# Gated bidirectional attention followed by a top-two mixture of experts

A Trainium2 kernel in Tile, and a series of changes to it. Each change is traced through the code, then its result is given.

The first part works through the token groups with attention products in PSUM and leaves queries and partial rows in the DRAM tiles `qT_d` and `r_d`. The router then goes through the 32 token tiles in steps: TensorE makes the logits, VectorE chooses two experts and places each token in a row, and GpSimd scatters the rows into `buf_d`. The last part loads each expert's 640 rows over the SP queue and multiplies them by the weights with a seven-product block scheme. Tracked reads and writes of tiles give the semaphores; `issue_after` adds issue order on one engine, the group `scatters` frees the scatters from each other, and manual dependencies tie expert 0's loads to them.

## The inputs

The reference program's inputs, by name, type and shape:

~~~text
x: float32 [1, 4096, 512]
ctx_1024: float32 [1, 3202, 512]
g_xattn: float32 [1]
g_ffn: float32 [1]
L0_xattn_w_sim: float32 [1536]
L0_xattn_b_sim: float32 [1]
L0_xattn_W_qv: float32 [2048, 512]
L0_xattn_b_qv: float32 [512]
L0_ffn_w_router: float32 [512, 8]
L0_ffn_b_router: float32 [8]
L0_ffn_w1: float32 [8, 512, 2048]
L0_ffn_b1: float32 [8, 2048]
L0_ffn_w2: float32 [8, 2048, 512]
L0_ffn_b2: float32 [8, 512]
~~~

## The kernel

This version passes the check below. Parts that the changes do not touch are left out, as marked.

~~~python
from contextlib import ExitStack
import concourse.bass as bass
from concourse import mybir, bass_isa
from concourse.masks import make_identity, make_upper_triangular
F32 = mybir.dt.float32
I32 = mybir.dt.int32
AF = mybir.ActivationFunctionType
ALU = mybir.AluOpType
AX = mybir.AxisListType
PSUM = bass.MemoryType.PSUM
DRAM = bass.MemoryType.DRAM
P = 128
EPS = 1e-5
EXP_FLOOR = -87.33654
def gated_layer(ctx, tc, x, x_t, ctxt, ctxt_t, ctxt_c, ctxt_r, g_xattn, g_ffn, w_sim, w_sim_r, b_sim, W_qv, W_qv_t, b_qv, b_qv_c, w_router, b_router, w1, b1, w2, b2, out):
    nc = tc.nc
    N, D = x.shape
    L = ctxt.shape[0]
    E, _, FF = w1.shape
    NT = N // P
    DC = D // P
    NF = FF // P
    CAP = max(1, int(1.25 * N / E))
    NST = CAP // P
    TG = 4 * P
    BW = D // 2 + E // 2
    B1 = D // 2 + E
    NG = N // TG
    assert NT * P == N and DC * P == D and NF * P == FF and NST * P == CAP and D == TG and L % 2 == 0 and NG * TG == N
    const = ctx.enter_context(tc.tile_pool(name="const", bufs=1))
    dram = ctx.enter_context(tc.tile_pool(name="dram", bufs=1, space=DRAM))
    ident = const.tile([P, P], F32, name="ident")
    make_identity(nc, ident)
    upper = const.tile([P, P], F32, name="upper")
    make_upper_triangular(nc, upper, val=1.0, diag=False)
    ones = const.tile([P, P], F32, name="ones")
    nc.vector.memset(ones, 1.0)
    neghalf = const.tile([P, 1], F32, name="neghalf")
    nc.gpsimd.memset(neghalf, -0.5)
    ws = const.tile([P, 3 * DC], F32, name="ws")
    NR = L % P
    wv = const.tile([P, 1 + NR, D], F32, name="wv")
    bsim = const.tile([P, 1], F32, name="bsim")
    gx = const.tile([P, 1], F32, name="gx")
    gf = const.tile([P, 1], F32, name="gf")
    bqv = const.tile([P, D], F32, name="bqv")
    tgx, tgf = gx, gf
    qT_d = [dram.tile([P, DC, TG], F32, name=f"qT_d{g}", tag=f"qT_d{g}") for g in range(NG)]
    r_d = [dram.tile([P, 2, BW], F32, name=f"r_d{t}", tag=f"r_d{t}") for t in range(NT)]
    R = D + 4
    buf_d = dram.tile([E * CAP, R], F32, name="buf_d", tag="buf_d")
    hz = const.tile([P, NG, DC + 1], F32, name="hz")
    lmax = const.tile([P, NG], F32, name="lmax")
    hc = const.tile([P, DC], F32, name="hc")
    wrc = const.tile([P, DC, E], F32, name="wrc")
    we = const.tile([P, 4, DC, E], F32, name="we")
    sd = const.tile([P, NT], F32, name="sd")
    def transposed(pool, src, name):
        ps = pool.tile([P, DC, P], F32, name=name, tag="tr")
        for c in range(DC):
            moved.append(nc.tensor.transpose(ps[:, c, :], src[:, c * P : (c + 1) * P], ident))
        return ps
    moved = []
    NJ = L // (2 * P)
    LH = NJ * P
    LC = 2 * LH
    JH = NJ // 2
    PAIRS = [[j, j + 1] for j in range(0, NJ, 2)]
    assert NJ % 4 == 0 and LC + P + NR == L and 0 < NR <= 2
    with ExitStack() as s1:
        ee = s1.enter_context(tc.tile_pool(name="ee", bufs=1))
        kv = s1.enter_context(tc.tile_pool(name="kv", bufs=1))
        st = s1.enter_context(tc.tile_pool(name="st", bufs=5))
        sb = s1.enter_context(tc.tile_pool(name="sb1", bufs=1))
        sm = s1.enter_context(tc.tile_pool(name="sm1", bufs=2))
        ps_m = s1.enter_context(tc.tile_pool(name="ps_m1", bufs=6, space=PSUM))
        ps_tr = s1.enter_context(tc.tile_pool(name="ps_tr", bufs=2, space=PSUM))
        tt, ts, stt = nc.vector.tensor_tensor, nc.vector.tensor_scalar, nc.vector.scalar_tensor_tensor
        kt_d = [dram.tile([P, 4, 2, P], F32, name=f"kt_d{j}", tag=f"kt_d{j}") for j in range(NJ)]
        kc_d = dram.tile([P, 4, 2, P], F32, name="kc_d", tag="kc_d")
        KSLOT = {"1": 0, "2": 1, "4": 2, "7": 3, "5": 4, "6": 5, "3": 6}
        vs_d = [dram.tile([P, 4, JH, 256], F32, name=f"vs_d{i}", tag=f"vs_d{i}") for i in range(2)]
        vd_d = dram.tile([P, 256], F32, name="vd_d", tag="vd_d")
        wt_d = dram.tile([P, 8, DC, BW], F32, name="wt_d", tag="wt_d")
        bcol = kv.tile([P, DC], F32, name="bcol")
        be = kv.tile([P, E], F32, name="be")
        E_t = []
        T_t = []
        def bank(name):
            return ps_m.tile([P, 2, 256], F32, name=name, tag="m")
        def diag_rows(dst, name, col):
            dg = sb.tile([P, 4, P], F32, name=f"dg{name}", tag="dg")
            tt(dg, ident.unsqueeze(1).to_broadcast([P, 4, P]), col.unsqueeze(2).to_broadcast([P, 4, P]), ALU.mult)
            return nc.tensor.matmul(dst, ones, dg.rearrange("p a b -> p (a b)"), start=True, stop=True)
        sw = kv.tile([P, 1 + NR], F32, name="sw")
        kr = kv.tile([P, NR], F32, name="kr")
        cr = kv.tile([P, DC, NR], F32, name="cr")
# ... lines 98 to 109 left out
        mr_d = [dram.tile([2, 4, P], F32, name=f"mr_d{g}", tag=f"mr_d{g}") for g in range(NG)]
        eb_d = [dram.tile([1 + NR, 4, P], F32, name=f"eb_d{g}", tag=f"eb_d{g}") for g in range(NG)]
        def row_of(d):
            return d.flatten().partition_broadcast(P)
        def times_rows(q, dst, name):
            for k in range(1 + NR):
                junk = sb.tile([P, 4, P], F32, name=f"jq{name}_{k}", tag="dg").rearrange("p a b -> p (a b)")
                stt(junk, q, 1.0, wv[:, k, :], ALU.mult, ALU.mult, accum_out=dst[:, k : k + 1])
        def in_turn(prev, ops):
            for op in ops:
                with tc.issue_after(prev.ins) if prev is not None else ExitStack():
                    prev = op()
            return prev
        def right_sums(g, qT, Qp, amid=()):
            B11, B12, B21, B22 = (Qp[:, r : r + 2, c : c + 256] for r in (0, 2) for c in (0, 256))
            T1, T2, T4 = (sb.tile([P, 2, 256], F32, name=f"q{k}_{g}", tag=f"qt{k}") for k in (1, 2, 4))
# ... lines 126 to 133 left out
        def stage_a_first():
            qT = sb.tile([P, DC, TG], F32, name="qT0", tag="qT", bufs=2)
            Qp = sb.tile([P, DC, TG], F32, name="Qp0", tag="Qp")
            junk = sm.tile([P, 1], F32, name="junk", tag="m1")
# ... lines 138 to 147 left out
            for t in range(4):
                q = sb.tile([P, D], F32, name=f"q{t}", tag="q" if t < 3 else "mb", bufs=3 if t < 3 else 1)
# ... lines 150 to 153 left out
            mv = sm.tile([P, 4, 2], F32, name="mv4_0", tag="mv4")
            ve = sm.tile([P, 4], F32, name="ve4_0", tag="ve4")
            rstd = sm.tile([P, 4], F32, name="rs4_0", tag="mm")
            last = pw = None
            for h in (0, 2):
                st_ = [sm.tile([P, 6], F32, name=f"st{t}", tag="st") for t in (h, h + 1)]
# ... lines 160 to 178 left out
            def queries(h, c):
                dst, a = (z[:, c, h * 256 : (h + 1) * 256] for z in (Qp, qT))
                w3, w2 = ws[:, 2 * DC + c : 2 * DC + c + 1], ws[:, DC + c : DC + c + 1]
                if h and c >= DC // 2:
                    return nc.scalar.activation(dst, a, AF.Identity, scale=w3, bias=w2)
                return ts(dst, a, w3, w2, ALU.mult, ALU.add)
# ... lines 185 to 187 left out
            S = [key_sums(kt) for kt in keys]
# ... lines 189 to 207 left out
        def left_rows(g, xw):
            tt(xw[:, :, 1:], xw[:, :, 1:], kr.unsqueeze(1).to_broadcast([P, 4, NR]), ALU.add)
            mr_ = sm.tile([P, 4], F32, name=f"mx{g}", tag="mxr")
            nc.vector.tensor_reduce(mr_, xw[:, :, 1:], AX.X, ALU.max)
            left[g] = xw, mr_
        def stage_a_rest(qs):
            w23 = sb.tile([P, 2, D], F32, name="w23", tag="vs", bufs=2)
            with tc.issue_after(queue[-1].ins):
                nc.sync.dma_start(w23.rearrange("p k d -> p (k d)"), w_sim_r[D:].partition_broadcast(P))
            for r in range(NR):
                junk = sb.tile([P, 4, P], F32, name=f"jk{r}", tag="dg").rearrange("p a b -> p (a b)")
# ... lines 219 to 221 left out
            xw = sm.tile([P, 4, 1 + NR], F32, name="xw0", tag="xw")
# ... lines 223 to 226 left out
            dg = sb.tile([P, 4, P], F32, name="dgb", tag="dg")
            for c in range(DC):
                ts(dg[:, c, :], ones, bcol[:, c : c + 1], None, ALU.mult)
            ps = ps_tr.tile([P, DC, P], F32, name="beps", tag="tr")[:, 0, :E]
# ... lines 231 to 233 left out
        def router_weights():
            parts = [[], [], [], []]
            a = sb.tile([P, DC, TG], F32, name="wq1", tag="hqT")
            parts[1].append((a, 0, D))
            a = sb.tile([P, 4, 2, BW], F32, name="wq2", tag="xr").rearrange("p a b c -> p (a b c)")[:, : DC * D]
            parts[2].append((a.rearrange("p (c f) -> p c f", c=DC), 0, D))
            for i, k in enumerate((2, 4)):
                parts[0].append((sb.tile([P, DC, 256], F32, name=f"wq0_{i}", tag=f"hs{k}"), i * 256, 256))
            for c in range(DC):
                t2 = ee.tile([P, 2, 256], F32, name=f"wq3_{c}", tag=f"T2{c}").rearrange("p a b -> p (a b)")
# ... lines 244 to 258 left out
            return products
        def behind(mm, products, n):
            for _ in range(n):
                with tc.issue_after(mm.ins):
                    mm = next(products, mm)
            return mm
        def stage_n(g):
            mv = sm.tile([P, 4, 2], F32, name=f"mv4_{g}", tag="mv4")
            xw = sm.tile([P, 4, 1 + NR], F32, name=f"xw{g}", tag="xw")
            mr = sm.tile([P, 2, 4], F32, name=f"mr{g}", tag="mr")
            mrb = sb.tile([P, 2, TG], F32, name=f"mrb{g}", tag="vc" if g > 1 else "hs1", bufs=2 if g > 1 else 1)
            for i in range(4):
                t = 4 * g + i
                q = sb.tile([P, D], F32, name=f"q{t}", tag="q", bufs=3)
                with tc.issue_after(queue[-1].ins):
                    nc.sync.dma_start(q, x[t * P : (t + 1) * P, :])
                st_ = sm.tile([P, 6], F32, name=f"st{t}", tag="st")
# ... lines 276 to 278 left out
            ve = sm.tile([P, 4], F32, name=f"ve4_{g}", tag="ve4")
# ... lines 280 to 286 left out
        def stage_w(g, mr, xw):
            shape = [P, 4, 1 + NR]
            ms = sm.tile(shape, F32, name=f"ms{g}", tag="ms")
# ... lines 290 to 293 left out
        def load_queries(g):
            qT = sb.tile([P, DC, TG], F32, name=f"qT{g}", tag="qT", bufs=2)
            with tc.issue_after(queue[-1].ins):
                nc.sync.dma_start(qT, x_t[:, :, g * TG : (g + 1) * TG])
            return qT
        def stage_a(g, qT, mrb, last, exp):
# ... lines 300 to 302 left out
            Qp = sb.tile([P, DC, TG], F32, name=f"Qp{g}", tag="Qp")
# ... lines 304 to 311 left out
        def load_raw(j):
            kt = st.tile([P, 7, 2, P], F32, name=f"ktb{j}", tag="st")
            with tc.issue_after(queue[-1].ins):
                queue.append(nc.sync.dma_start(kt[:, 0:4].rearrange("p a b w -> p (a b) w"), ctxt_t[:, j, :, :]))
            return kt
# ... lines 317 to 324 left out
        def build(j):
            kt = load_raw(j)
            with tc.issue_after(live["sums"].ins):
                for op in key_sums(kt):
                    op()
            return kt
        def build_rest():
            kc = st.tile([P, 4, 2, P], F32, name="kcb", tag="st")
            queue.append(nc.sync.dma_start(kc[:, 0:2].rearrange("p a b w -> p (a b) w"), ctxt_c))
            tt(kc[:, 2], kc[:, 0], kc[:, 1], ALU.add)
            nc.scalar.mul(kc[:, 3], kc[:, 0], -1.0)
            return kc
        def rows_of_pair(j):
            vc = st.tile([P, 2, D], F32, name=f"vc{j}", tag="st")
# ... lines 339 to 345 left out
        def left_sums(name, vc, dst):
            vs = sb.tile([P, 4, 256], F32, name=f"vs{name}", tag="vs", bufs=2)
            A11, A21, A12, A22 = (vc[:, h, c : c + 256] for h in range(2) for c in (0, 256))
            tt(vs[:, 0, :], A21, A22, ALU.add)
            tt(vs[:, 1, :], vs[:, 0, :], A11, ALU.subtract)
            tt(vs[:, 2, :], A11, A21, ALU.subtract)
            total = tt(vs[:, 3, :], A12, vs[:, 1, :], ALU.subtract)
            nc.scalar.dma_start(dst, vs)
            return total
        def build_values(j, vc):
            return left_sums(f"v{j}", vc, vs_d[j // JH][:, :, j % JH, :])
        def build_rest_values(vc):
            vd = sb.tile([P, 256], F32, name="vd", tag="vs", bufs=2)
            tt(vd, vc[:, :256], vc[:, 256:], ALU.subtract)
            nc.scalar.dma_start(vd_d, vd)
        def build_weights(c):
            vc = sb.tile([P, 2, 2, BW], F32, name=f"wc{c}", tag="vc", bufs=2)
# ... lines 363 to 371 left out
            wt = sb.tile([P, 4, BW], F32, name=f"wt{c}", tag="vs", bufs=2)
# ... lines 373 to 377 left out
        def load_keys(g, j):
            kt = st.tile([P, 7, 2, P], F32, name=f"kt{g}_{j}", tag="st")
            nc.sync.dma_start(kt[:, :3].rearrange("p a b w -> p (a b) w"), ctxt_t[:, j, :6, :])
            queue.append(nc.sync.dma_start(kt[:, 3:], kt_d[j]))
            return kt
        def load_rest(g):
            kc = st.tile([P, 4, 2, P], F32, name=f"kc{g}", tag="st")
            queue.append(nc.sync.dma_start(kc, kc_d))
            return kc
        def load_values(g, p, i, rest):
            vt = st.tile([P, JH + 1, 256], F32, name=f"vt{g}_{p}_{i}".replace(", ", "_"), tag="st")
# ... lines 389 to 399 left out
        def rest_of(c):
            return ctxt[LC : LC + P, c : c + 256]
        def chain(name, prod, done, first=False):
            def tmp(k):
                return sb.tile([P, 2, 256], F32, name=f"{k}{name}", tag=k)
# ... lines 405 to 433 left out
        def stage_s(g):
            B = live[g]["B"]
            M = sb.tile([P, 2, 2, 256], F32, name=f"M{g}", tag="M")
            E_t.clear()
            kts = live.pop("kts") if g == 0 else {}
            for jj, js in enumerate(PAIRS):
# ... lines 440 to 447 left out
                e = ee.tile([P, 2, 2, 2, 256], F32, name=f"E{g}_{jj}", tag=f"E{jj}")
# ... lines 449 to 493 left out
            ec = ee.tile([P, 2, 256], F32, name=f"Ec{g}", tag="Ec")
# ... lines 495 to 505 left out
            ps = ps_tr.tile([P, 4, P], F32, name=f"mps{g}", tag="tr")
# ... lines 507 to 510 left out
            mt = sm.tile([P, 4], F32, name=f"mt{g}", tag="mt")
            nc.vector.tensor_reduce(mt, ps, AX.X, ALU.max)
            tt(mt, mt, left[g][1], ALU.max)
            ps = ps_tr.tile([P, 4, P], F32, name=f"mbps{g}", tag="tr").rearrange("p a b -> p (a b)")
# ... lines 515 to 517 left out
            m = sm.tile([P, 4], F32, name=f"m{g}", tag="mm")
# ... lines 519 to 522 left out
            m1 = sm.tile([P, 1], F32, name=f"m1{g}", tag="m1")
            nc.vector.tensor_reduce(m1, m, AX.X, ALU.max)
            nc.gpsimd.partition_all_reduce(lmax[:, g : g + 1], m1, P, bass_isa.ReduceOp.max)
            nl = sm.tile([P, 1], F32, name=f"nl{g}", tag="nl")
            nc.gpsimd.tensor_scalar(nl, lmax[:, g : g + 1], -1.0, None, ALU.mult)
            live[g]["m"], live[g]["nl"] = m, nl
            mb = sb.tile([P, 2, 256], F32, name=f"mb{g}", tag="mb")
            nc.scalar.copy(mb.rearrange("p a b -> p (a b)"), ps)
            live[g]["mt"], live[g]["mb"] = mt, mb
        def stage_e(g, first):
# ... lines 533 to 544 left out
            def sums(lr, jj, SM):
                if jj:
                    tt(SM, E_t[0][:, lr] if jj == 1 else SM, E_t[jj][:, lr], ALU.add)
            def close(lr, SM):
                tt(SM[:, 0], SM[:, 0], SM[:, 1], ALU.add)
                tt(mb[:, lr, :], SM[:, 0, 0, :], SM[:, 0, 1, :], ALU.add)
                tt(mb[:, lr, :], mb[:, lr, :], ec[:, lr, :], ALU.add)
# ... lines 552 to 556 left out
            for lr in range(2):
                SM = sb.tile([P, 2, 2, 256], F32, name=f"SM{g}_{lr}", tag="M")
                for jj in range(n_jj + 1):
# ... lines 560 to 566 left out
                    if jj:
                        sums(lr, jj - 1, SM)
                        if lr and not first:
                            if jj == 1:
                                continue
                            for k in ([0, 1] if jj == 2 else [jj - 1]):
                                e = E_t[k]
                                t2 = ee.tile([P, 2, 256], F32, name=f"T2{g}_{k}", tag=f"T2{k}")
# ... lines 575 to 578 left out
        def stage_v(g, early, between):
            E, T = list(E_t), list(T_t)
            hqT = sb.tile([P, DC, TG], F32, name=f"hqT{g}", tag="hqT")
# ... lines 582 to 595 left out
            def rows_and_bias():
                xr = sb.tile([P, 4, 2, BW], F32, name=f"xr{g}", tag="xr")
# ... lines 598 to 646 left out
            else:
                def right(lr, h):
                    return lambda j: E[j // 2][:, lr, h, j % 2, :]
                def right_t(j):
                    return T[j // 2][:, j % 2, :]
                def one(name):
                    ps = bank(f"{name}v{g}")
                    return ps, [ps[:, b, :] for b in range(2)]
                def tmp(k):
                    return sb.tile([P, 2, 256], F32, name=f"{k}v{g}", tag=k)
                def out(i, j):
                    return hqT[:, 2 * i : 2 * i + 2, j * 256 : (j + 1) * 256]
# ... lines 659 to 689 left out
            def rest_rows():
# ... lines 691 to 694 left out
                ps = ps_tr.tile([P, 4, P], F32, name=f"rsps{g}", tag="tr")
# ... lines 696 to 699 left out
                ri = sm.tile([P, 4], F32, name=f"ri{g}", tag="ri")
# ... lines 701 to 708 left out
            def left_operand():
                A11, A21 = (hqT[:, :, c : c + 256] for c in (0, 256))
                A12, A22 = (v["qT"][:, :, c : c + 256] for c in (0, 256))
                S1, S2, S4 = (sb.tile([P, DC, 256], F32, name=f"hs{k}_{g}", tag=f"hs{k}") for k in (1, 2, 4))
# ... lines 713 to 723 left out
        def pooled(g):
            eb = sm.tile([P, 1 + NR, 4], F32, name=f"eb{g}", tag="eb")
# ... lines 726 to 728 left out
            ebb = sb.tile([P, TG], F32, name=f"ebb{g}", tag="ebb")
            nc.gpsimd.dma_start(ebb, row_of(eb_d[g][0]))
            if g == 0:
                prb = [
                    ee.tile([P, 2, 256], F32, name=f"prb{g}_{r}", tag=f"T2{4 + r}").rearrange("p a b -> p (a b)")
# ... lines 734 to 737 left out
            else:
                prb = sb.tile([P, NR, TG], F32, name=f"prb{g}", tag="vs", bufs=2)
# ... lines 740 to 743 left out
        def stage_z(g):
# ... lines 745 to 748 left out
            for c in range(DC):
                junk = sb.tile([P, 4, P], F32, name=f"jz{g}_{c}", tag="dg").rearrange("p a b -> p (a b)")
                stt(junk, v["qT"][:, c, :], 1.0, ebb, ALU.mult, ALU.mult, accum_out=hz[:, g, c : c + 1])
        def stage_d(g):
# ... lines 753 to 755 left out
            def banks(name):
                return [bank(f"{name}d{g}_{m}").rearrange("p a b -> p (a b)")[:, :BW] for m in range(2)]
            def prod(ps, p, start=True, stop=True):
                wt = st.tile([P, DC, BW], F32, name=f"wp{g}_{p}", tag="st")
# ... lines 760 to 766 left out
            def tmp(k):
                return sb.tile([P, 2, BW], F32, name=f"{k}d{g}", tag=k)
            def out(c, i, j):
                for m in range(2):
                    r = xs[:, 2 * i + m, j, :]
                    stt(r, c[m], ri[:, 2 * i + m : 2 * i + m + 1], r, ALU.mult, ALU.add)
            def total(dst, ps, u):
                for m in range(2):
                    tt(dst[:, m, :], ps[m], u[:, m, :], ALU.add)
                return dst
            def out_sum(ps, u, i, j):
                c = total(tmp("p1"), ps, u)
                out([c[:, m, :] for m in range(2)], i, j)
# ... lines 780 to 802 left out
        RH = R // 2
        zero = kv.tile([P, RH + 2], F32, name="zero")
# ... lines 805 to 810 left out
        for g in range(NG):
# ... lines 812 to 815 left out
            def early():
                if g + 1 < NG:
                    live["qT"] = load_queries(g + 1)
            def between():
                if g + 1 < NG:
                    with tc.issue_after(live[g]["last"].ins):
# ... lines 822 to 836 left out
        gm = sm.tile([P, 1], F32, name="gm", tag="m1")
        nc.vector.tensor_reduce(gm, lmax, AX.X, ALU.max, negate=True)
        fac = sm.tile([P, NG], F32, name="fac", tag="fac", bufs=1)
# ... lines 840 to 842 left out
        hsum = sm.tile([P, DC + 1], F32, name="hsum", tag="hsum", bufs=1)
        nc.vector.tensor_reduce(hsum, hs.rearrange("p t k -> p k t"), AX.X, ALU.add)
        zi = sm.tile([P, 1], F32, name="zi", tag="zi", bufs=1)
        nc.vector.reciprocal(zi, hsum[:, DC : DC + 1])
        ts(hc, hsum[:, :DC], zi, None, ALU.mult)
    wpool = ctx.enter_context(tc.tile_pool(name="wpool", bufs=1, side="right", reuse_waits="tile"))
    weights = {}
    FH = FF // 2
    KH = FH // P
    KQ = KH // 2
    def load_half(e, h):
        w1_t = wpool.tile([P, DC, FH], F32, name=f"w1_{e}_{h}", tag="w1", bufs=2)
        nc.sync.dma_start(w1_t, w1[e, :, h * FH : (h + 1) * FH].rearrange("(c p) f -> p c f", p=P))
        w2_t = wpool.tile([P, KH, D], F32, name=f"w2_{e}_{h}", tag="w2", bufs=2)
        nc.sync.dma_start(w2_t, w2[e, h * FH : (h + 1) * FH, :].rearrange("(c p) d -> p c d", p=P))
        weights[e, h] = (w1_t, w2_t)
    G = 4
    with ExitStack() as s2:
        c2 = s2.enter_context(tc.tile_pool(name="c2", bufs=1, reuse_waits="tile"))
        sb = s2.enter_context(tc.tile_pool(name="sb2", bufs=3, reuse_waits="tile"))
        sm = s2.enter_context(tc.tile_pool(name="sm2", bufs=4, reuse_waits="tile"))
        ps_mm = s2.enter_context(tc.tile_pool(name="ps_mm", bufs=3, space=PSUM, reuse_waits="tile"))
        ps_po = s2.enter_context(tc.tile_pool(name="ps_po", bufs=1, space=PSUM, reuse_waits="tile"))
        ps_id = s2.enter_context(tc.tile_pool(name="ps_id", bufs=1, space=PSUM, reuse_waits="tile"))
        W1 = c2.tile([P, DC, 2, B1], F32, name="W1")
        W4 = c2.tile([P, DC, D], F32, name="W4")
# ... lines 869 to 882 left out
        br = c2.tile([P, E], F32, name="br")
        nc.sync.dma_start(br, b_router.partition_broadcast(P))
        rev_i = c2.tile([P, E], I32, name="rev_i")
        nc.gpsimd.iota(rev_i, pattern=[[-1, E]], base=E, channel_multiplier=0)
        rev = c2.tile([P, E], F32, name="rev")
        nc.vector.tensor_copy(rev, rev_i)
        past_i = c2.tile([P, 1], I32, name="past_i")
        nc.gpsimd.iota(past_i, pattern=[[0, 1]], base=2 * E * CAP, channel_multiplier=1)
        past = c2.tile([P, 1], F32, name="past")
        nc.vector.tensor_copy(past, past_i)
        tok_i = c2.tile([P, NT], I32, name="tok_i")
        nc.gpsimd.iota(tok_i, pattern=[[P, NT]], base=0, channel_multiplier=1)
        tok = c2.tile([P, NT], F32, name="tok")
        nc.vector.tensor_copy(tok, tok_i)
        sno_i = c2.tile([P, E * NST], I32, name="sno_i")
        nc.gpsimd.iota(sno_i, pattern=[[P, E * NST]], base=0, channel_multiplier=1)
        sno = const.tile([P, E * NST], F32, name="sno")
        nc.vector.tensor_copy(sno, sno_i)
        first_i = c2.tile([P, E], I32, name="first_i")
# ... lines 902 to 913 left out
        def small(name, shape, dt=F32):
            return sm.tile(shape, dt, name=name, tag=name.rstrip("0123456789"), bufs=3)
# ... lines 916 to 922 left out
        def tile_mm(s, i):
            t = s.tiles[i]
            g, q = divmod(t, 4)
            if g not in qTs:
                qTs[g] = sb.tile([P, DC, TG], F32, name=f"q2T{g}", tag="q2T")
                ld = nc.sync.dma_start(qTs[g], qT_d[g])
                if g == 3:
                    with tc.issue_after(ld.ins):
                        load_half(0, 0)
            r = sb.tile([P, 2, BW], F32, name=f"r2_{t}", tag="r2", bufs=6)
            nc.sync.dma_start(r, r_d[t])
            ps = ps_mm.tile([P, 2, 512], F32, name=f"x1p{t}", tag="mm")
            for j in range(2):
                for c in range(DC):
                    mm = nc.tensor.matmul(
                        ps[:, j, :B1], qTs[g][:, c, q * P : (q + 1) * P], W1[:, c, j, :], start=(c == 0), stop=(c == DC - 1)
                    )
            x1 = sb.tile([P, D], F32, name=f"x1_{t}", tag="x1", bufs=G + 2)
            with tc.issue_after(chosen[-1]) if s.n == 2 and i else ExitStack():
                stt(
                    x1.rearrange("p (j d) -> p j d", j=2), ps[:, :, :256], tgx, r[:, :, :256], ALU.mult, ALU.add,
                    accum_out=s.sum[:, i : i + 1],
                )
            junk = sb.tile([P, D], F32, name=f"jx{t}", tag="jx", bufs=2)
            sq = nc.scalar.activation(
                junk, x1, AF.Square, scale=-float(D), bias=s.sum[:, i : i + 1], accum_out=s.ssd[:, i : i + 1]
            )
            with tc.issue_after(sq.ins):
                nc.scalar.dma_start(out[t * P : (t + 1) * P, :], x1)
            l_ = s.lg[:, i, :]
            stt(
                l_.rearrange("p (j e) -> p j e", j=2), ps[:, 0, 256:B1].rearrange("p (j e) -> p j e", j=2), tgx,
                r[:, :, 256:], ALU.mult, ALU.add,
            )
            s.ldone = stt(l_, ps[:, 1, 256:B1], sd[:, t : t + 1], l_, ALU.mult, ALU.add)
            s.x1.append(x1)
            return mm
        def scale(s):
            g, n = s.g, s.n
            s.rstd = small(f"rstd{g}", [P, n])
            nc.gpsimd.tensor_scalar(s.rstd, s.ssd, float(D) ** -3, EPS, ALU.mult, ALU.add)
            return nc.gpsimd.tensor_tensor(s.rstd, s.rstd, neghalf.to_broadcast([P, n]), ALU.pow)
        def choose(s):
            g, n = s.g, s.n
            def T(name, shape):
                return small(f"{name}{g}", shape)
            def wide(a):
                return a.unsqueeze(2).to_broadcast([P, n, E])
            lg = s.lg
            with tc.issue_after(placed[-1]) if placed else ExitStack():
                tt(lg, lg, wide(s.rstd), ALU.mult)
            tt(lg, lg, br.unsqueeze(1).to_broadcast([P, n, E]), ALU.add)
            nb = T("nb", [P, n])
            with tc.issue_after(placed[-1]) if placed else ExitStack():
                stt(nb, s.sum, -1.0 / D, s.rstd, ALU.mult, ALU.mult)
            s.xn = sb.tile([P, n, R], F32, name=f"xn{g}", tag="xn", bufs=5)
            revw = rev.unsqueeze(1).to_broadcast([P, n, E])
            mx = T("mx", [P, 2, n])
            red(mx[:, 0, :], lg, AX.X, ALU.max)
            d = T("d", [P, n, E])
            tt(d, lg, wide(mx[:, 0, :]), ALU.subtract)
            ts(d, d, EXP_FLOOR, None, ALU.max)
            gate = T("gate", [P, n, E])
            nc.scalar.activation(gate, d, AF.Exp)
            s.oh = T("oh", [P, 2, n, E])
            s.rv = T("rv", [P, 2, n])
            eq = T("eq", [P, n, E])
            left = T("left", [P, n, E])
            for k in range(2):
                if k:
                    stt(left, s.oh[:, 0], -1000.0, d, ALU.mult, ALU.add)
                    red(mx[:, 1, :], left, AX.X, ALU.max)
                    tt(eq, left, wide(mx[:, 1, :]), ALU.is_equal)
                    tt(eq, eq, revw, ALU.mult)
                else:
                    stt(eq, d, 0.0, revw, ALU.is_equal, ALU.mult)
                red(s.rv[:, k, :], eq, AX.X, ALU.max)
                tt(s.oh[:, k], eq, wide(s.rv[:, k, :]), ALU.is_equal)
            s.g2 = T("gtwo", [P, n])
            nc.scalar.activation(s.g2, mx[:, 1, :], AF.Exp)
            s.gs = T("gs", [P, n])
            red(s.gs, gate, AX.X, ALU.add)
            for i, x1 in enumerate(s.x1):
                nc.scalar.activation(
                    s.xn[:, i, :D], x1, AF.Identity, scale=s.rstd[:, i : i + 1], bias=nb[:, i : i + 1]
                )
            s.mask = T("mask", [P, n, E])
            tt(s.mask, s.oh[:, 0], s.oh[:, 1], ALU.add)
            for i in range(n):
                if i + 1 < n:
                    dst = s.base[:, i + 1, :]
                elif s.next is not None:
                    dst = s.next.base[:, 0, :]
                else:
                    continue
                chosen.append(tt(dst, s.base[:, i, :], s.mask[:, i, :], ALU.add).ins)
            if s.next is None:
                before = T("before", [P, 2, n, E])
                tt(before, s.first.unsqueeze(1).unsqueeze(1).to_broadcast([P, 2, n, E]), s.oh, ALU.mult)
                s.far = T("far", [P, 2, n])
                red(s.far, before, AX.X, ALU.add)
                stt(s.far, s.rv, -float(CAP), s.far, ALU.mult, ALU.add)
        def place(s):
            g, n = s.g, s.n
            def T(name, shape, dt=F32):
                return small(f"{name}{g}", shape, dt)
            ps = ps_po.tile([P, G, E], F32, name=f"pos{g}", tag="pos")[:, :n, :]
# ... lines 1030 to 1034 left out
            red(pos, tmp, AX.X, ALU.add)
            keep = T("keep", [P, 2, n])
            stt(keep, s.rv, float(CAP), pos, ALU.mult, ALU.add)
            ts(keep, keep, float((E + 1) * CAP), None, ALU.is_lt)
            if s.next is None:
                stt(pos, s.far, float((E + 1) * CAP - 1), pos, ALU.add, ALU.subtract)
            stt(pos, pos, past, keep, ALU.subtract, ALU.mult)
            s.sidx = T("sidx", [P, 2, n], I32)
            ts(s.sidx, pos, past, None, ALU.add)
            nc.scalar.copy(s.xn[:, :, D + 3], s.sidx[:, 0, :])
            nc.scalar.copy(s.xn[:, :, D + 2], tok[:, s.tiles[0] : s.tiles[0] + n])
            tt(keep[:, 1, :], keep[:, 1, :], s.g2, ALU.mult)
            wsum = T("wsum", [P, n])
            tt(wsum, keep[:, 0, :], keep[:, 1, :], ALU.add)
            stt(wsum, s.gs, 1e-6, wsum, ALU.mult, ALU.max)
            nc.vector.reciprocal(wsum, wsum)
            done = stt(
                s.xn[:, :, D : D + 2].rearrange("p g k -> p k g"),
                keep, tgf, wsum.unsqueeze(1).to_broadcast([P, 2, n]), ALU.mult, ALU.mult,
            )
            if s.next is not None and s.next.n < G:
                placed.append(done.ins)
        def dispatch(s, i, k):
            sc = nc.gpsimd.indirect_dma_start(
                out=buf_d[:, :],
                out_offset=bass.IndirectOffsetOnAxis(ap=s.sidx[:, k, i : i + 1], axis=0),
                in_=s.xn[:, i, :],
                in_offset=None,
                bounds_check=E * CAP - 1,
                oob_is_err=False,
            )
            (scatters if s.next is not None else late).append(sc.ins)
            tc.declare_no_dep(sc.ins, group="scatters", reason="slots are unique")
            tc.add_to_no_dep_group("scatters", sc.ins)
        placed, chosen = [], []
        def idle_work(mm, n):
            for _ in range(n):
                with tc.issue_after(mm.ins):
                    mm = nc.tensor.matmul(idle, ones, ident.unsqueeze(1).to_broadcast([P, 4, P]), start=True, stop=True)
            return mm
        idle = ps_id.tile([P, D], F32, name="idle", tag="idle")
        prev, s, scaled = None, begin(0), []
        nc.vector.tensor_copy(s.base[:, 0, :], first_i)
        routed = []
        def send(n):
            for _ in range(min(n, len(routed))):
                with tc.issue_after((scatters[-1:] + late[-1:])[-1]) if scatters else ExitStack():
                    dispatch(*routed.pop(0))
        def place_prev():
            if prev is not None:
                place(prev)
                routed.extend((prev, i, k) for i in range(prev.n) for k in range(2))
        for g in range(len(STEPS)):
            s.next = begin(g + 1) if g + 1 < len(STEPS) else None
            if prev is not None:
                choose(prev)
            for i in range(2):
                mm = tile_mm(s, i)
            if s.n > 2:
                with tc.issue_after(mm.ins):
                    place_prev()
                with tc.issue_after(scaled[-1].ins) if scaled else ExitStack():
                    send(4)
                for i in range(2, s.n):
                    tile_mm(s, i)
            sc = scale(s)
            scaled.append(sc)
            if s.n == 2:
                with tc.issue_after(mm.ins):
                    place_prev()
                mm = prev.counted
            if s.next is None:
                s.first = ps_mm.tile([P, 2, 512], F32, name="first", tag="mm")[:, 0, :E]
                with tc.issue_after(mm.ins):
                    mm = nc.tensor.matmul(s.first, ones, s.base[:, 0, :], start=True, stop=True)
            with tc.issue_after(sc.ins):
                send({4: 4, 3: 3, 2: 5}[s.n])
            prev, s = s, s.next
        choose(prev)
        with tc.issue_after(idle_work(mm, 7).ins):
            place_prev()
        idle_work(prev.counted, 5)
        send(len(routed))
    with ExitStack() as s3:
        sb = s3.enter_context(tc.tile_pool(name="sb3", bufs=2, reuse_waits="tile"))
        cb = s3.enter_context(tc.tile_pool(name="cb3", bufs=1, reuse_waits="tile"))
        ps_m = s3.enter_context(tc.tile_pool(name="ps_m", bufs=6, space=PSUM, reuse_waits="tile"))
        ps_tr = s3.enter_context(tc.tile_pool(name="ps_tr3", bufs=2, space=PSUM, reuse_waits="tile"))
        b1_t = cb.tile([P, E * NF], F32, name="b1_t", tag="b1")
        nc.sync.dma_start(b1_t, b1)
        HC = CAP // 2
        MH = 2 * P
        DH = D // 2
        tt = nc.vector.tensor_tensor
        accs = []
        for i in range(NST):
            a = cb.tile([P, D], F32, name=f"acc{i}", tag=f"acc{i}")
            nc.gpsimd.memset(a, 0.0)
            accs.append(a)
        def bank(name):
            return ps_m.tile([P, 512], F32, name=name, tag="m")
        def left_sums(S1, S2, S4, A11, A12, A21, A22):
            tt(S1, A21, A22, ALU.add)
            tt(S2, S1, A11, ALU.subtract)
            tt(S4, A12, S2, ALU.subtract)
            return tt(A21, A11, A21, ALU.subtract)
        def prod(ps, A, B, start=True, stop=True):
            for i, (a, b) in enumerate(zip(A, B)):
                mm = nc.tensor.matmul(
                    ps, a, b, start=start and i == 0, stop=stop and i == len(A) - 1, skip_group_check=True
                )
            return mm
        def seven(tag, n, A11, A12, A22, S1, S2, S3, S4, B11, B21, B22, T1, T2, T3, T4, done, p1=None):
            there = p1 is not None
            if not there:
                pa = bank(f"pa{tag}")[:, :n]
                prod(pa, A11, B11, stop=False)
                p1 = sb.tile([P, HC], F32, name=f"p1{tag}", tag="p1")[:, :n]
# ... lines 1153 to 1155 left out
            u2 = sb.tile([P, HC], F32, name=f"u2{tag}", tag="u2")[:, :n]
# ... lines 1157 to 1159 left out
            u3 = sb.tile([P, HC], F32, name=f"u3{tag}", tag="u3")[:, :n]
# ... lines 1161 to 1164 left out
            if not there:
                prod(pa, A12, B21, start=False)
                done("11", pa, None)
            p4 = bank(f"p4{tag}")[:, :n]
            prod(p4, A22, T4)
            done("21", p4, u3)
            prod(pb, S4, B22, start=False)
            done("12", pb, u2)
        row_loads, summed = [], {}
        def expert_in(e, amid=None):
            xT = cb.tile([P, DC, CAP], F32, name=f"bT{e}", tag="bT")
            cf = sb.tile([P, NST], F32, name=f"cf{e}", tag="cf", bufs=E)
            ti = sb.tile([P, NST], I32, name=f"ti{e}", tag="ti", bufs=E)
            xbs, behind = [], None
            for s in range(NST):
                xb = sb.tile([P, R], F32, name=f"xb{e}_{s}", tag="xb", bufs=NST)
                ld = nc.sync.dma_start(xb, buf_d[e * CAP + s * P : e * CAP + (s + 1) * P, :])
                row_loads.append(ld.ins)
                if e == 0:
                    for i in scatters if (s + 1) * P <= CAP - len(late) // 2 * P else scatters + late:
                        tc.add_manual_dep(
                            ld.ins, i.name, mybir.DependencyInfo(mybir.DependencyClass.Sync, mybir.DependencyReason.DATA),
                            reason="every token is in its slot",
                        )
                with tc.issue_after(behind.ins) if behind is not None else ExitStack():
                    ps = transposed(ps_tr, xb, f"bps{e}_{s}")
                (nc.vector.tensor_copy if s % 2 and (amid is None or s > 2) else nc.scalar.copy)(
                    xT[:, :, s * P : (s + 1) * P], ps
                )
                xbs.append(xb)
                if amid is not None and s * P < HC <= (s + 1) * P:
                    between = amid(*([xT[:, k, :HC] for k in c] for c in ((0, 1), (2, 3))))
                    behind = [next(between) for _ in range(KQ - 1)][-1]
            if amid is not None:
                between.send(moved[-1])
            B11, B12, B21, B22 = (xT[:, r : r + 2, c : c + HC] for r in (0, 2) for c in (0, HC))
            T1, T2, T4 = (cb.tile([P, 2, HC], F32, name=f"x{k}_{e}", tag=f"x{k}") for k in (1, 2, 4))
            tt(T1, B12, B11, ALU.subtract)
            tt(T2, B22, T1, ALU.subtract)
            tt(B12, B22, B12, ALU.subtract)
            last = tt(T4, B21, T2, ALU.subtract)
            with tc.issue_after(last.ins):
                for s, xb in enumerate(xbs):
                    c, k = cf[:, s : s + 1], e * NST + s
                    dc = sb.tile([P, 1], F32, name=f"dc{e}_{s}", tag="dc")
                    nc.vector.tensor_copy(ti[:, s : s + 1], xb[:, D + 2 : D + 3])
                    tt(dc, xb[:, D : D + 1], xb[:, D + 1 : D + 2], ALU.subtract)
                    tt(c, xb[:, D + 3 : D + 4], sno[:, k : k + 1], ALU.is_equal)
                    nc.vector.scalar_tensor_tensor(c, dc, c, xb[:, D + 1 : D + 2], ALU.mult, ALU.add)
            summed[e] = last.ins
            return tuple([b[:, k, :] for k in range(2)] for b in (B11, B21, B22, T1, T2, B12, T4)), cf, ti
        def rows_of(ti, s):
            return bass.IndirectOffsetOnAxis(ap=ti[:, s : s + 1], axis=0)
        def w1_sums(e, h):
            W = weights[e, h][0]
            A11, A12, A21, A22 = (W[:, c : c + 2, f * P * KQ : (f + 1) * P * KQ] for f in (0, 1) for c in (0, 2))
            S1, S2, S4 = (cb.tile([P, 2, P * KQ], F32, name=f"w1s{k}_{e}_{h}", tag=f"w1s{k}") for k in (1, 2, 4))
            left_sums(S1, S2, S4, A11, A12, A21, A22)
            return A11, A12, A22, S1, S2, A21, S4
        def w2_sums(e, h):
            W = weights[e, h][1]
            B11, B12, B21, B22 = (W[:, k : k + KQ, d : d + DH] for k in (0, KQ) for d in (0, DH))
            T1, T2, T3, T4 = (cb.tile([P, KQ, DH], F32, name=f"w2t{k}_{e}_{h}", tag=f"w2t{k}") for k in (1, 2, 3, 4))
            tt(T1, B12, B11, ALU.subtract)
            tt(T2, B22, T1, ALU.subtract)
            tt(T3, B22, B12, ALU.subtract)
            tt(T4, B21, T2, ALU.subtract)
            return tuple([b[:, k, :] for k in range(KQ)] for b in (B11, B21, B22, T1, T2, T3, T4))
        stored = []
        w1s = w1_sums(0, 0)
        early = {}
        def early_products(B11, B21):
            early["h"] = hT = cb.tile([P, KH, CAP], F32, name="h0_0", tag="h")
            mm = None
            for f in range(KQ):
                A11, A12 = ([a[:, k, f * P : (f + 1) * P] for k in range(2)] for a in w1s[:2])
                pa = bank(f"pe{f}")[:, :HC]
                with tc.issue_after(mm.ins) if mm is not None else ExitStack():
                    prod(pa, A11, B11, stop=False)
                early[f] = cb.tile([P, D], F32, name=f"e1_{f}", tag=f"o{f}")[:, :HC]
                nc.scalar.copy(early[f], pa)
                last = prod(pa, A12, B21, start=False)
                nc.scalar.activation(hT[:, f, :HC], pa, AF.Gelu, bias=b1_t[:, f : f + 1])
                mm = yield last
        nxt = expert_in(0, early_products)
        with tc.issue_after(row_loads[-1]):
            load_half(0, 1)
        for e in range(E):
            b2_t = sb.tile([P, D], F32, name=f"b2_{e}", tag="b2")
            nc.sync.dma_start(b2_t, b2[e].partition_broadcast(P))
            xs, cf, ti = nxt
            for s in range(NST):
# ... lines 1257 to 1260 left out
                for i in stored:
                    tc.add_manual_dep(
# ... lines 1263 to 1266 left out
            outs = [cb.tile([P, D], F32, name=f"o{e}_{s}", tag=f"o{s}") for s in range(NST)]
            for h in range(2):
                W2 = weights.pop((e, h))[1] if (e, h) != (0, 0) else weights[0, 0][1]
                weights[e, h] = (None, W2)
                hT = early.pop("h") if "h" in early else cb.tile([P, KH, CAP], F32, name=f"h{e}_{h}", tag="h")
                hS = [cb.tile([P, KQ, MH], F32, name=f"hs{k}_{e}_{h}", tag=f"hs{k}") for k in (1, 2, 4)]
                for f in range(KQ):
# ... lines 1274 to 1287 left out
                    A = [[a[:, k, f * P : (f + 1) * P] for k in range(2)] for a in w1s]
                    seven(f"h{e}_{h}_{f}", HC, *A, *xs, hidden, early.pop(f, None))
                    left_sums(
                        hS[0][:, f, :], hS[1][:, f, :], hS[2][:, f, :],
                        lo[:, :MH], hi[:, :MH], lo[:, MH : 2 * MH], hi[:, MH : 2 * MH],
# ... lines 1293 to 1296 left out
                if ahead < 2 * E:
                    n_e, n_h = divmod(ahead, 2)
                    if n_h == 0:
                        nxt = expert_in(n_e)
                    w1s_next = w1_sums(n_e, n_h)
                else:
                    w1s_next = None
                if ahead + 1 < 2 * E:
                    load_half(*divmod(ahead + 1, 2))
                def keep(dst, ps, u):
                    if h == 0 and u is None:
                        nc.scalar.copy(dst, ps)
                    elif h == 0:
                        tt(dst, ps, u, ALU.add)
                    else:
                        if u is not None:
                            tt(dst, dst, u, ALU.add)
                        tt(dst, ps, dst, ALU.add)
                ps = bank(f"op{e}_{h}")
                for k in range(KH):
                    nc.tensor.matmul(ps, hT[:, k, 2 * MH :], W2[:, k, :], start=(k == 0), stop=(k == KH - 1))
                keep(outs[NST - 1], ps, None)
                for m in range(2):
                    lo, hi = hT[:, :KQ, :], hT[:, KQ:, :]
                    c = slice(m * P, (m + 1) * P)
                    c2 = slice(MH + m * P, MH + (m + 1) * P)
                    A = [
# ... lines 1324 to 1328 left out
                    def result(block, ps, u):
                        i, j = int(block[0]) - 1, int(block[1]) - 1
                        keep(outs[2 * i + m][:, j * DH : (j + 1) * DH], ps, u)
# ... lines 1332 to 1344 left out
_PRE = ("L0_xattn_", "L0_ffn_")
def kernel(**inputs):
# ... lines 1347 to 1391 left out
    for name, v in arrays.items():
        feeds[f"in_{name}"] = np.ascontiguousarray(v)
        aps[name] = nc.dram_tensor(f"in_{name}", v.shape, mybir.dt.from_np(v.dtype), kind="ExternalInput").ap()
    aps["out"] = nc.dram_tensor("out", shape[1:], F32, kind="ExternalOutput").ap()
# ... lines 1396 to 1400 left out
~~~

## The check

Each version is built for the chip and then run in the instruction-level simulator with its race detector on. The run must end, and the outputs must be finite and agree with the reference within bounds. A version can fail by a data race (a PSUM bank conflict among them), a semaphore race, a deadlock, NaN or inf, wrong values, a read of memory that it has not written, or a refusal by the build. The simulator fills memory that was never written with NaN and refuses most reads of bytes that still belong to an earlier tile. Tile gives a tile its slot at its first write; tiles of one tag take their slots in the order in which the code first writes them, while other ready work may be reordered; a deadlock over slots is found when the kernel is built.

## Change 1, to the kernel above

~~~diff
--- before.py
+++ after.py
@@ -1066,6 +1066,8 @@
             (scatters if s.next is not None else late).append(sc.ins)
             tc.declare_no_dep(sc.ins, group="scatters", reason="slots are unique")
             tc.add_to_no_dep_group("scatters", sc.ins)
+            if s.next is None:
+                tc.add_to_no_dep_group("late", sc.ins)
         placed, chosen = [], []
         def idle_work(mm, n):
             for _ in range(n):
@@ -1094,7 +1096,7 @@
                 with tc.issue_after(mm.ins):
                     place_prev()
                 with tc.issue_after(scaled[-1].ins) if scaled else ExitStack():
-                    send(4)
+                    send({4: 4, 3: 2}[s.n])
                 for i in range(2, s.n):
                     tile_mm(s, i)
             sc = scale(s)
@@ -1108,7 +1110,7 @@
                 with tc.issue_after(mm.ins):
                     mm = nc.tensor.matmul(s.first, ones, s.base[:, 0, :], start=True, stop=True)
             with tc.issue_after(sc.ins):
-                send({4: 4, 3: 3, 2: 5}[s.n])
+                send({4: 4, 3: 5, 2: 5}[s.n])
             prev, s = s, s.next
         choose(prev)
         with tc.issue_after(idle_work(mm, 7).ins):
@@ -1181,7 +1183,10 @@
                 ld = nc.sync.dma_start(xb, buf_d[e * CAP + s * P : e * CAP + (s + 1) * P, :])
                 row_loads.append(ld.ins)
                 if e == 0:
-                    for i in scatters if (s + 1) * P <= CAP - len(late) // 2 * P else scatters + late:
+                    near = (s + 1) * P <= CAP - len(late) // 2 * P
+                    if near:
+                        tc.declare_no_dep(ld.ins, group="late", reason="the last step's rows lie behind these")
+                    for i in scatters if near else scatters + late:
                         tc.add_manual_dep(
                             ld.ins, i.name, mybir.DependencyInfo(mybir.DependencyClass.Sync, mybir.DependencyReason.DATA),
                             reason="every token is in its slot",
~~~

The change puts the last step's scatters into a group `late`, exempts expert 0's near loads of `buf_d` from that group, and moves part of the three-tile steps' sends behind `scale`. Two things are to be checked: whether no scatter in `late` writes a row of `buf_d` that a near load reads, and whether every postponed scatter reads its own step's `s.sidx` and `s.xn` before their slots are reused.

`CAP` is 640. In the last step `stt(pos, s.far, float((E + 1) * CAP - 1), pos, ALU.add, ALU.subtract)` turns the row round: `s.far` is the expert's next row before the step minus `CAP * rv`, and `rv` is E - e, so a token of rank r in that step goes to row 640(e + 1) - 1 - r. A token's two choices name different experts, so with n tiles r stays below 128n. A token without `keep` gets `past`, 10240 or more, which `bounds_check` drops. `len(late)` is 2n, so the near loads end at row 640 - 128n, where the lowest late row of expert 0 begins. No late scatter writes a near row, and scatters outside `late` keep their edges.

A three-tile step sent 4 + 3 and now sends 2 + 5, seven in both cases, so `routed` is equally long when the step ends. Each entry carries its own `prev`. `sidx` has three slots and `xn` five, a slot passes on only after all accessors of its tile, and the postponed scatters still precede the next step's `place` in the code. Each reads its own step's data.

Verdict: it passes the check.

Result: the version passed the check.

## Change 2, on top of change 1

~~~diff
--- before.py
+++ after.py
@@ -1066,8 +1066,6 @@
             (scatters if s.next is not None else late).append(sc.ins)
             tc.declare_no_dep(sc.ins, group="scatters", reason="slots are unique")
             tc.add_to_no_dep_group("scatters", sc.ins)
-            if s.next is None:
-                tc.add_to_no_dep_group("late", sc.ins)
         placed, chosen = [], []
         def idle_work(mm, n):
             for _ in range(n):
@@ -1185,7 +1183,7 @@
                 if e == 0:
                     near = (s + 1) * P <= CAP - len(late) // 2 * P
                     if near:
-                        tc.declare_no_dep(ld.ins, group="late", reason="the last step's rows lie behind these")
+                        tc.declare_no_dep(ld.ins, group="scatters", reason="the rows that count are named below")
                     for i in scatters if near else scatters + late:
                         tc.add_manual_dep(
                             ld.ins, i.name, mybir.DependencyInfo(mybir.DependencyClass.Sync, mybir.DependencyReason.DATA),
~~~

The change drops the group `late` and declares expert 0's near loads free of dependencies on the whole group `scatters`, leaving the manual dependencies as they are. Two things are to be checked: whether the `add_manual_dep` edges still make each near load wait for every scatter that can write its rows, and whether the scatters in `late` write only rows of `buf_d` behind those loads.

`dispatch` runs `tc.add_to_no_dep_group("scatters", sc.ins)` for every scatter, whichever list it enters. If the last step has two tiles, `len(late)` is 4, so `near` covers s = 0 to 2, rows 0 to 383. `tc.declare_no_dep(ld.ins, group="scatters", ...)` exempts each of these loads from every scatter. The `add_manual_dep` calls for them name pairs out of these, `ld.ins` and a member of the group, and the exemption holds for the pair. No wait that these pairs would give is left.

Take a `dispatch(s, i, k)` of a step before the last, a member of `scatters`. It may write any row of `buf_d`, those of expert 0 included, from the GpSimd queue. The load for s = 2 reads rows 256 to 383 from the SP queue. The Trainium skill's page "DMA: Bandwidth & Descriptors" says that only a wait for the full completion increment orders two DMAs. Here the load can read before the scatter has landed.

The late scatters do stay behind: their rows for expert 0 are 639 - r with r below 256, so 384 and up. The race on `buf_d` comes from the ordinary scatters.

Verdict: it fails with a data race.

Result: the version failed with a data race.

~~~text
RaceCondition: Single-core race (core 0)
READ(buf_d_120) without proper synchronization with prior op WRITE(buf_d_120) that updates DMASW5_49 to 176, but this READ only waited on DMASW5_49 >= 160. Both are SDMA packets (numbered per (queue, engine) ring, over the whole run, in the order their producers registered them): prior is packet #85 on SWDGE queue 0 (qPoolDynamic) engine 3; current is packets on HWDGE queue of SP (qSPDynamicHW) engines 0,1,2,3,4,5,6,7,8,9,10,11,12,13,14,15 (#628 on engine 0): different DMA queues, and nothing but a waited semaphore orders packets across queues. Remedy: wait the earlier DMA's semaphore before i [cut]
[cut]
~~~

## Change 3, on top of change 1

~~~diff
--- before.py
+++ after.py
@@ -1066,8 +1066,6 @@
             (scatters if s.next is not None else late).append(sc.ins)
             tc.declare_no_dep(sc.ins, group="scatters", reason="slots are unique")
             tc.add_to_no_dep_group("scatters", sc.ins)
-            if s.next is None:
-                tc.add_to_no_dep_group("late", sc.ins)
         placed, chosen = [], []
         def idle_work(mm, n):
             for _ in range(n):
@@ -1096,7 +1094,7 @@
                 with tc.issue_after(mm.ins):
                     place_prev()
                 with tc.issue_after(scaled[-1].ins) if scaled else ExitStack():
-                    send({4: 4, 3: 2}[s.n])
+                    send(4)
                 for i in range(2, s.n):
                     tile_mm(s, i)
             sc = scale(s)
~~~

The change stops adding the last step's scatters to the group `late`, which the near loads still name, and lets three-tile steps send four scatters ahead of their last tile. Two things are to be checked: whether `declare_no_dep` on a group without members leaves the near loads correctly ordered, and whether each scatter sent earlier reads `s.sidx` and `s.xn` that `place` has finished writing.

After the change `dispatch` adds a scatter to the group "scatters" only, so "late" has no member. `tc.declare_no_dep(ld.ins, group="late", ...)` frees a load from dependencies on members of that group, and without members it removes no pair. Every scatter names `out=buf_d[:, :]` and every load reads a slice of `buf_d`, so the tracked read-after-write stands for all scatters, the last step's included. The manual edges to `scatters` stand beside it. The near loads wait for more than their rows need, and they are ordered.

In a three-tile step `place_prev()` comes before `send(4)`. `choose` writes columns `:D` of `s.xn`; `place` writes D and D + 1 with `done`, D + 2 and D + 3 with two scalar copies, and `s.sidx` with `ts(s.sidx, pos, past, None, ALU.add)`. That is all 516 columns, and a scatter reads both tiles, so it waits for every writer. `min(n, len(routed))` stops at an empty list. The edge to `scaled[-1].ins` points to the preceding step's `scale`, and all these edges run from earlier code to later, so none closes a circle.

Verdict: it passes the check.

Result: the version passed the check.

## Change 4, on top of change 1

~~~diff
--- before.py
+++ after.py
@@ -856,6 +856,18 @@
         w2_t = wpool.tile([P, KH, D], F32, name=f"w2_{e}_{h}", tag="w2", bufs=2)
         nc.sync.dma_start(w2_t, w2[e, h * FH : (h + 1) * FH, :].rearrange("(c p) d -> p c d", p=P))
         weights[e, h] = (w1_t, w2_t)
+    wsum_pool = ctx.enter_context(tc.tile_pool(name="wsums", bufs=1, reuse_waits="tile"))
+    def w1_sums(e, h):
+        W = weights[e, h][0]
+        A11, A12, A21, A22 = (W[:, c : c + 2, f * P * KQ : (f + 1) * P * KQ] for f in (0, 1) for c in (0, 2))
+        S1, S2, S4 = (wsum_pool.tile([P, 2, P * KQ], F32, name=f"w1s{k}_{e}_{h}", tag=f"w1s{k}") for k in (1, 2, 4))
+        tt = nc.vector.tensor_tensor
+        return (A11, A12, A22, S1, S2, A21, S4), [
+            lambda: tt(S1, A21, A22, ALU.add),
+            lambda: tt(S2, S1, A11, ALU.subtract),
+            lambda: tt(A21, A11, A21, ALU.subtract),
+            lambda: tt(S4, A12, S2, ALU.subtract),
+        ]
     G = 4
     with ExitStack() as s2:
         c2 = s2.enter_context(tc.tile_pool(name="c2", bufs=1, reuse_waits="tile"))
@@ -969,8 +981,9 @@
             def wide(a):
                 return a.unsqueeze(2).to_broadcast([P, n, E])
             lg = s.lg
-            with tc.issue_after(placed[-1]) if placed else ExitStack():
-                tt(lg, lg, wide(s.rstd), ALU.mult)
+            with tc.issue_after(between[-1]) if between else ExitStack():
+                with tc.issue_after(placed[-1]) if placed else ExitStack():
+                    tt(lg, lg, wide(s.rstd), ALU.mult)
             tt(lg, lg, br.unsqueeze(1).to_broadcast([P, n, E]), ALU.add)
             nb = T("nb", [P, n])
             with tc.issue_after(placed[-1]) if placed else ExitStack():
@@ -1040,10 +1053,10 @@
                 stt(pos, s.far, float((E + 1) * CAP - 1), pos, ALU.add, ALU.subtract)
             stt(pos, pos, past, keep, ALU.subtract, ALU.mult)
             s.sidx = T("sidx", [P, 2, n], I32)
+            tt(keep[:, 1, :], keep[:, 1, :], s.g2, ALU.mult)
             ts(s.sidx, pos, past, None, ALU.add)
             nc.scalar.copy(s.xn[:, :, D + 3], s.sidx[:, 0, :])
             nc.scalar.copy(s.xn[:, :, D + 2], tok[:, s.tiles[0] : s.tiles[0] + n])
-            tt(keep[:, 1, :], keep[:, 1, :], s.g2, ALU.mult)
             wsum = T("wsum", [P, n])
             tt(wsum, keep[:, 0, :], keep[:, 1, :], ALU.add)
             stt(wsum, s.gs, 1e-6, wsum, ALU.mult, ALU.max)
@@ -1068,7 +1081,7 @@
             tc.add_to_no_dep_group("scatters", sc.ins)
             if s.next is None:
                 tc.add_to_no_dep_group("late", sc.ins)
-        placed, chosen = [], []
+        placed, chosen, between = [], [], []
         def idle_work(mm, n):
             for _ in range(n):
                 with tc.issue_after(mm.ins):
@@ -1101,6 +1114,11 @@
                     tile_mm(s, i)
             sc = scale(s)
             scaled.append(sc)
+            if g == 3:
+                w1s, ops = w1_sums(0, 0)
+            if 3 <= g < 7:
+                with tc.issue_after(s.ldone.ins):
+                    between.append(ops.pop(0)().ins)
             if s.n == 2:
                 with tc.issue_after(mm.ins):
                     place_prev()
@@ -1220,12 +1238,6 @@
             return tuple([b[:, k, :] for k in range(2)] for b in (B11, B21, B22, T1, T2, B12, T4)), cf, ti
         def rows_of(ti, s):
             return bass.IndirectOffsetOnAxis(ap=ti[:, s : s + 1], axis=0)
-        def w1_sums(e, h):
-            W = weights[e, h][0]
-            A11, A12, A21, A22 = (W[:, c : c + 2, f * P * KQ : (f + 1) * P * KQ] for f in (0, 1) for c in (0, 2))
-            S1, S2, S4 = (cb.tile([P, 2, P * KQ], F32, name=f"w1s{k}_{e}_{h}", tag=f"w1s{k}") for k in (1, 2, 4))
-            left_sums(S1, S2, S4, A11, A12, A21, A22)
-            return A11, A12, A22, S1, S2, A21, S4
         def w2_sums(e, h):
             W = weights[e, h][1]
             B11, B12, B21, B22 = (W[:, k : k + KQ, d : d + DH] for k in (0, KQ) for d in (0, DH))
@@ -1236,7 +1248,6 @@
             tt(T4, B21, T2, ALU.subtract)
             return tuple([b[:, k, :] for k in range(KQ)] for b in (B11, B21, B22, T1, T2, T3, T4))
         stored = []
-        w1s = w1_sums(0, 0)
         early = {}
         def early_products(B11, B21):
             early["h"] = hT = cb.tile([P, KH, CAP], F32, name="h0_0", tag="h")
@@ -1303,7 +1314,9 @@
                     n_e, n_h = divmod(ahead, 2)
                     if n_h == 0:
                         nxt = expert_in(n_e)
-                    w1s_next = w1_sums(n_e, n_h)
+                    w1s_next, ops = w1_sums(n_e, n_h)
+                    for op in ops:
+                        op()
                 else:
                     w1s_next = None
                 if ahead + 1 < 2 * E:
~~~

The change moves `w1_sums` to a pool `wsums`, spreads the first half's four operations over router steps, and multiplies `keep` by `s.g2` before `s.sidx` is written. Two things are to be checked: whether each operation finds `weights[0, 0]` loaded and `A21` in the state it expects, and whether the edges through `s.ldone`, `between` and `placed` leave the vector engine an order without a cycle.

`tile_mm` calls `load_half(0, 0)` at the first tile of token group 3, which is tile 12. With `G = 4` tiles in each of the first steps this happens in step 3, and `w1_sums(0, 0)` is called after that step's tiles, so `weights[0, 0]` exists and each operation waits for the DMA into it. `ops.pop(0)` runs in steps 3 to 6: S1 = A21 + A22, S2 = S1 - A11, A21 = A11 - A21, S4 = A12 - S2. S1 reads the loaded A21 in step 3, before step 5 overwrites it, and S4 does not read it. Thirty-two tiles need at least eight steps, so all four run.

`s.ldone` belongs to the step's own last tile. In the next step `choose` holds `tt(lg, lg, wide(s.rstd), ALU.mult)` behind `between[-1]` and `placed[-1]`, both recorded earlier. Every edge runs from earlier code to later, as data dependencies do, so the code's own order satisfies them all.

The moved multiplication follows `stt(pos, pos, past, keep, ALU.subtract, ALU.mult)`, the last reader of the old `keep`; `s.sidx` reads only `pos` and `past`. The rows do not change.

Verdict: it passes the check.

Result: the version passed the check.

## Change 5, on top of change 4

~~~diff
--- before.py
+++ after.py
@@ -981,9 +981,8 @@
             def wide(a):
                 return a.unsqueeze(2).to_broadcast([P, n, E])
             lg = s.lg
-            with tc.issue_after(between[-1]) if between else ExitStack():
-                with tc.issue_after(placed[-1]) if placed else ExitStack():
-                    tt(lg, lg, wide(s.rstd), ALU.mult)
+            with tc.issue_after(placed[-1]) if placed else ExitStack():
+                tt(lg, lg, wide(s.rstd), ALU.mult)
             tt(lg, lg, br.unsqueeze(1).to_broadcast([P, n, E]), ALU.add)
             nb = T("nb", [P, n])
             with tc.issue_after(placed[-1]) if placed else ExitStack():
~~~

The change removes from `choose` the edge that held the first multiplication of `lg` behind the latest operation in `between`. Two things are to be checked: whether the `w1_sums` operations and `choose` share no data that only that edge ordered, and whether the remaining edges through `s.ldone` and `placed` let tiles get their slots in any order the scheduler may pick.

The four operations of `w1_sums` read slices of `weights[0, 0][0]` and write S1, S2 and S4 in the pool `wsums` and A21 in the weight tile. The line that loses its edge reads `lg` and `s.rstd` and writes `lg`. No tile is in both lists. The sums' own order, S1 before S2, S1 before the new A21, S2 before S4, follows from tracked reads and writes, and `seven` reads the sums through the same tracking. The removed edge fixed issue order on VectorE and ordered no data.

`tt(lg, lg, wide(s.rstd), ALU.mult)` works in place on a tile that `tile_mm` has already written, so moving it moves no first write and takes no slot. S1, S2 and S4 have one slot each; the first half's tiles are the first of their tags. The next holders come from `w1_sums(n_e, n_h)`, which stands after the `seven` calls that use the first set. The edges to `s.ldone` and `placed[-1]` point to instructions earlier in the code, and so do the releases that the next holders of S1, S2 and S4 wait for. A sum may now slip behind `choose`, and nothing that it waits for lies behind it.

Verdict: it passes the check.

Result: the version passed the check.

## Change 6, on top of change 4

~~~diff
--- before.py
+++ after.py
@@ -1053,10 +1053,10 @@
                 stt(pos, s.far, float((E + 1) * CAP - 1), pos, ALU.add, ALU.subtract)
             stt(pos, pos, past, keep, ALU.subtract, ALU.mult)
             s.sidx = T("sidx", [P, 2, n], I32)
-            tt(keep[:, 1, :], keep[:, 1, :], s.g2, ALU.mult)
             ts(s.sidx, pos, past, None, ALU.add)
             nc.scalar.copy(s.xn[:, :, D + 3], s.sidx[:, 0, :])
             nc.scalar.copy(s.xn[:, :, D + 2], tok[:, s.tiles[0] : s.tiles[0] + n])
+            tt(keep[:, 1, :], keep[:, 1, :], s.g2, ALU.mult)
             wsum = T("wsum", [P, n])
             tt(wsum, keep[:, 0, :], keep[:, 1, :], ALU.add)
             stt(wsum, s.gs, 1e-6, wsum, ALU.mult, ALU.max)
@@ -1109,7 +1109,7 @@
                 with tc.issue_after(mm.ins):
                     place_prev()
                 with tc.issue_after(scaled[-1].ins) if scaled else ExitStack():
-                    send({4: 4, 3: 2}[s.n])
+                    send(4)
                 for i in range(2, s.n):
                     tile_mm(s, i)
             sc = scale(s)
@@ -1238,6 +1238,12 @@
             return tuple([b[:, k, :] for k in range(2)] for b in (B11, B21, B22, T1, T2, B12, T4)), cf, ti
         def rows_of(ti, s):
             return bass.IndirectOffsetOnAxis(ap=ti[:, s : s + 1], axis=0)
+        def w1_sums(e, h):
+            W = weights[e, h][0]
+            A11, A12, A21, A22 = (W[:, c : c + 2, f * P * KQ : (f + 1) * P * KQ] for f in (0, 1) for c in (0, 2))
+            S1, S2, S4 = (cb.tile([P, 2, P * KQ], F32, name=f"w1s{k}_{e}_{h}", tag=f"w1s{k}") for k in (1, 2, 4))
+            left_sums(S1, S2, S4, A11, A12, A21, A22)
+            return A11, A12, A22, S1, S2, A21, S4
         def w2_sums(e, h):
             W = weights[e, h][1]
             B11, B12, B21, B22 = (W[:, k : k + KQ, d : d + DH] for k in (0, KQ) for d in (0, DH))
@@ -1248,6 +1254,7 @@
             tt(T4, B21, T2, ALU.subtract)
             return tuple([b[:, k, :] for k in range(KQ)] for b in (B11, B21, B22, T1, T2, T3, T4))
         stored = []
+        w1s = w1_sums(0, 0)
         early = {}
         def early_products(B11, B21):
             early["h"] = hT = cb.tile([P, KH, CAP], F32, name="h0_0", tag="h")
@@ -1314,9 +1321,7 @@
                     n_e, n_h = divmod(ahead, 2)
                     if n_h == 0:
                         nxt = expert_in(n_e)
-                    w1s_next, ops = w1_sums(n_e, n_h)
-                    for op in ops:
-                        op()
+                    w1s_next = w1_sums(n_e, n_h)
                 else:
                     w1s_next = None
                 if ahead + 1 < 2 * E:
~~~

The change restores the earlier place of the `keep` multiplication and `send(4)`, and defines `w1_sums` again on `cb`, calling it for the first half after the router, whose steps keep their `w1_sums` operations. Two things are to be checked: whether `A21` of `weights[0, 0]` holds the loaded weights when the later call reads it, and whether the `w1s` tiles of `wsums` and `cb` fit SBUF together.

The router still runs `w1s, ops = w1_sums(0, 0)` at `g == 3` and pops one operation in each of steps 3 to 6. The third, `tt(A21, A11, A21, ALU.subtract)`, overwrites a quarter of the weight tile in place, so from step 5 on that quarter holds A11 - A21. The weights are not loaded again before `w1s = w1_sums(0, 0)` in the expert part, and that call takes its slices from the same `weights[0, 0][0]`. Tracking puts it after the overwrite.

`left_sums` then computes from the changed quarter. S1 becomes A11 - A21 + A22 where A21 + A22 is meant. S2 becomes A22 - A21, and S4 = A12 - S2 inherits the error. Its last line subtracts a second time and brings back the original A21, up to rounding, where A11 - A21 is meant. `seven` receives these as S1 to S4, and together they are the sums for a matrix with A11 - A21 in place of A21. The blocks "11" and "12" do not depend on A21; the blocks "21" and "22" of the hidden values of expert 0's first half are wrong, and its tokens carry them into the output.

The second place adds one set of three tiles, 3 KiB times `KQ` per partition. The two sets are separate tiles, so space has no part in the wrong values.

Verdict: it gives wrong values.

Result: the version gave wrong values.

~~~text
output 0 (1, 4096, 512): relative error 4.031e-02 (under 2e-2 is asked for); farthest at (0, 2809, 414): 0.3288816213607788 for -0.479117214679718
~~~
